# A change to a kernel

A Trainium2 kernel in raw Bass. Each change is traced through the code before it is run; then its result is given, and at the end why.

## The inputs

From the reference program:

~~~python
kernel_name = 'mk_pixart_resid_d2_seqx_r4_68aa6a'
~~~

The reference program's inputs, by name, type and shape:

~~~text
x: float32 [16, 256, 256]
cond_1024: float32 [16, 256]
ctx_1024: float32 [16, 256, 256]
L0_xcond_W: float32 [256, 256]
L0_xcond_U: float32 [256, 256]
L0_ffn_Win: float32 [256, 64]
L0_ffn_bin_: float32 [64]
L0_ffn_W1: float32 [64, 16]
L0_ffn_b1: float32 [64, 16]
L0_ffn_W2: float32 [64, 16]
L0_ffn_b2: float32 [64]
L0_ffn_Wout: float32 [64, 256]
L0_ffn_bout: float32 [256]
L1_xcond_attn1_wq: float32 [256, 1024]
L1_xcond_attn1_wk: float32 [256, 1024]
L1_xcond_attn1_wv: float32 [256, 1024]
L1_xcond_attn1_wo: float32 [1024, 256]
L1_xcond_attn1_bo: float32 [256]
L1_xcond_attn2_wq: float32 [256, 1024]
L1_xcond_attn2_wk: float32 [256, 1024]
L1_xcond_attn2_wv: float32 [256, 1024]
L1_xcond_attn2_wo: float32 [1024, 256]
L1_xcond_attn2_bo: float32 [256]
L1_xcond_ff_w1: float32 [256, 2048]
L1_xcond_ff_b1: float32 [2048]
L1_xcond_ff_w2: float32 [1024, 256]
L1_xcond_ff_b2: float32 [256]
L1_xcond_norm1_w: float32 [256, 512]
L1_xcond_norm1_b: float32 [512]
L1_xcond_norm2_w: float32 [256, 512]
L1_xcond_norm2_b: float32 [512]
L1_xcond_norm3_w: float32 [256, 512]
L1_xcond_norm3_b: float32 [512]
L1_ffn_router_w: float32 [8, 256]
L1_ffn_wg: float32 [8, 256, 1024]
L1_ffn_wu: float32 [8, 256, 1024]
L1_ffn_wd: float32 [8, 1024, 256]
~~~

## The kernel

This version passes the check below. Parts that the changes do not touch are left out, as marked.

~~~python
from contextlib import ExitStack, contextmanager
import concourse.bass as bass
from concourse import mybir
ALU = mybir.AluOpType
ACT = mybir.ActivationFunctionType
AX = mybir.AxisListType
F32 = mybir.dt.float32
F32R = mybir.dt.float32r
U32 = mybir.dt.uint32
BF16 = mybir.dt.bfloat16
P = 128
class Tally:
# ... lines 13 to 15 left out
    def next(self, more=1):
        self.n += more
        return self.base + self.n
# ... lines 19 to 22 left out
    before = [(t, t.base, t.n) for t in tallies]
# ... lines 24 to 32 left out
def build(nc, x_in, cond_in, ctx_in, L0W, L0U, Win, bin_, W1, b1, W2, b2, Wout, bout,
          wq1, wk1, wv1, wo1, bo1, wq2, wk2, wv2, wo2, bo2, ffw1, ffb1, ffw2, ffb2,
          n1w, n1b, n2w, n2b, n3w, n3b, router_w, wg, wu, wd, out):
    B, S, D = x_in.shape
    DK = D // P
    BT = S // P
    GB = 2
# ... lines 40 to 50 left out
    E = router_w.shape[0]
    NFE = wg.shape[2] // P
    CAP = int(1.25 * B * S / E)
    ET = CAP // P
    EH = CAP // 2
# ... lines 56 to 60 left out
    ROW = D + E
# ... lines 62 to 66 left out
    with ExitStack() as ctx:
# ... lines 68 to 71 left out
        bank = [ctx.enter_context(nc.psum_tensor(f"bank{i}", [P, 512], F32)) for i in range(8)]
# ... lines 73 to 83 left out
        ident = sb("ident", [P, P])
# ... lines 85 to 113 left out
        def carve(tensor, sizes):
            at, views = 0, []
# ... lines 116 to 133 left out
        def as_f32(ap):
            return ap.bitcast(F32)
# ... lines 136 to 187 left out
        raw_hi = sem("raw_hi")
# ... lines 189 to 201 left out
        raw = [t[:, :, :].rearrange("p t d -> p (t d)") for t in (xg, z, hat, ctx_nat)]
# ... lines 203 to 214 left out
        pieces = []
# ... lines 216 to 250 left out
        def turned_ctx(act, g, k):
            act.wait_ge(ctx_turned, DK * g + k + 1)
            act.activation(ctxT[:, k, :], bank[6][:, :], ACT.Copy).then_inc(ctx_saved, 1)
# ... lines 254 to 263 left out
        def front_sp(sp):
# ... lines 265 to 272 left out
            sp.dma_start(fac2_dram.rearrange("w b d -> b w d"), as_f32(row_parts)).then_inc(rows_moved, 16)
            sp.wait_ge(rows_moved, 16)
            sp.dma_start(as_f32(fac_rows), fac2_dram.rearrange("w b d -> w (b d)")).then_inc(rows_moved, 16)
# ... lines 276 to 279 left out
            def store_cut(i):
                sp.wait_ge(tile_cut, i + 1)
                sp.dma_start(cut_tiles[IN_FRONT[i]], as_f32(cut_flat[i % CR])).then_inc(tile_stored[i % CR], 16)
                if i + RT < len(IN_FRONT):
                    load_raw(i + RT)
            def load_piece(j):
                src = pieces[j][0]
                dst = staged[j] if len(src.shape) == 2 else staged[j].rearrange("p (h n) -> p h n", h=4)
                sp.dma_start(dst, src).then_inc(raw_in[j % 4], 16)
# ... lines 289 to 335 left out
        def front_pool(pool):
            pool.memset(ident[:, :], 0.0).then_inc(const_set, 1)
# ... lines 338 to 352 left out
            for g in range(G):
                if g + 2 < G:
                    power(g + 2)
                for i in cuts_of[g]:
                    pool.wait_ge(cut_hi, i + 1)
                    hi, lo = cut_parts(i)
                    lo_of(pool, lo, raw_tile[i % RT], hi, tile_cut)
                if 2 <= g < EARLY + 2:
                    j = g - 2
                    pool.wait_ge(raw_hi, j + 1)
                    lo_of(pool, pieces[j][2], staged[j], pieces[j][1], raw_lo)
        def front_act(act):
            def turned(g):
                act.wait_ge(tr_done, 2 * (g + 1))
                act.activation(nT[:, 1, :], bank[1][:, :], ACT.Copy).then_inc(hT_saved, 1)
            def tile_hi(i):
# ... lines 369 to 371 left out
                act.activation(cut_parts(i)[0], raw_tile[i % RT], ACT.Copy).then_inc(cut_hi, 1)
            def piece_hi(j):
# ... lines 374 to 377 left out
                act.activation(pieces[j][1], staged[j], ACT.Copy).then_inc(raw_hi, 1)
# ... lines 379 to 383 left out
            for g in range(G):
# ... lines 385 to 393 left out
                for b in range(GB):
                    act.wait_ge(s_done, GB * g + b + 1)
                    act.activation(attn[:, (GT * g + b * DK) * D:(GT * g + (b + 1) * DK) * D], bank[4 + b][:, :],
                                   ACT.Copy).then_inc(s_saved, 1)
# ... lines 398 to 407 left out
        def front_pe(pe):
# ... lines 409 to 434 left out
            def biases(g):
                for b in range(GB):
                    at = (GB * g + b) * D
# ... lines 438 to 472 left out
            pe.transpose(bank[7][:, 0:BIASES], bias_rows, ident[0:BIASES, 0:BIASES]).then_inc(emb_done, 1)
# ... lines 474 to 490 left out
        def piece_lo(dve, j):
            dve.wait_ge(raw_hi, j + 1)
            dve.tensor_tensor(pieces[j][2], staged[j], as_f32(pieces[j][1]), ALU.subtract).then_inc(raw_lo, 1)
# ... lines 494 to 501 left out
        def front_dve(dve):
# ... lines 503 to 510 left out
            def apply(g):
                dve.wait_ge(rstd_ready, g + 1)
                for t in range(GT):
                    dve.tensor_scalar(hat[:, t, :], xbuf[g % 2][:, t, :], aggr[:, t, 0:1], rstd[:, t:t + 1], ALU.subtract,
# ... lines 515 to 534 left out
            dve.tensor_tensor(row_parts[:, 1, :], bank[7][0:B, 0:D], as_f32(row_parts[:, 0, :]), ALU.subtract).then_inc(rows_hi, 1)
# ... lines 536 to 548 left out
            for k in range(DK):
                for c in range(PAIRS):
                    dve.tensor_tensor(attn_pair(k, c), attn_pair(k, c), col_k[k].unsqueeze(1).to_broadcast([P, 2, D]),
                                      ALU.subtract).then_inc(shifted, 1)
# ... lines 553 to 562 left out
            for i in LATE:
                dve.wait_ge(cut_hi, i + 1)
                hi, lo = cut_parts(i)
                dve.tensor_tensor(lo, raw_tile[i % RT], as_f32(hi), ALU.subtract).then_inc(tile_cut, 1)
# ... lines 567 to 636 left out
        RINGS = 4
# ... lines 638 to 676 left out
        inverted = sem("inverted")
        w_stored = sem("w_stored")
        slots_ready = sem("slots_ready")
        expert_cut = carve(parts, [2 * DK * NFE * P] * 2 + [NFE * D] * 2 + [DK * CAP] * 2 + [NFE * CAP] * 2)
        gu_p, down_p, xT_p, act_p = (expert_cut[2 * i:2 * i + 2] for i in range(4))
        first_cut = sem("first_cut")
        PIECE = 1024
        first = [(w[0, k * P:(k + 1) * P, :], *(part[:, (n * DK + k) * PIECE:(n * DK + k + 1) * PIECE] for part in gu_p))
                 for n, w in enumerate((wg, wu)) for k in range(DK)]
        (prob, eqm, cand, oh1, oh2, wm, memb, ge, keep, first_t, by_e, run, turned, iota_e, slot_e, tmp, tmp2, iota100,
         ex, less_t) = [c.rearrange("p (t e) -> p t e", t=NT) for c in carve(arena, [NT * E] * 20)]
        INT = mybir.dt.int32
        xg2 = flat(xgs[1])
        expert_i = xg2[:, 0:NT * E].bitcast(INT).rearrange("p (t e) -> p t e", t=NT)
        token_i = xg2[:, 256:256 + NT].bitcast(INT)
        token_f = xg2[:, 288:288 + NT]
        top_p, top_w = (xg2[:, 320 + 64 * i:384 + 64 * i].rearrange("p (c t) -> p c t", c=2) for i in two)
        by_token = xg2[:, 448:448 + 4 * NT].rearrange("p (c t) -> p c t", c=4)
        thr, part, room = (xg2[:, 576 + E * i:576 + E * (i + 1)] for i in range(3))
        thr_q, flag_q, passed, *_ = (xg2[:, 600 + i:601 + i] for i in range(8))
# ... lines 697 to 704 left out
        SPARE_T = (CAP + P) // P
# ... lines 706 to 728 left out
        assert P % E == 0 and NT * E % P == 0
# ... lines 730 to 744 left out
        LEAPS = (32, 8, 2)
        QUARTERINGS = 11
        COUNTS = len(LEAPS) + 1 + QUARTERINGS + 1
# ... lines 748 to 753 left out
        def routing_constants(dve):
# ... lines 755 to 761 left out
            dve.tensor_scalar(tile_b, token_f, token_f[:, 0:1], 1.0 / P, ALU.subtract, ALU.mult)
            dve.tensor_scalar(next_p, token_f[:, 0:1], 1.0, None, ALU.add)
            dve.tensor_tensor(less, upper[:, :], ones[:, :], ALU.subtract)
            dve.memset(first_t, 1.0).then_inc(consts_set, 1)
            dve.tensor_reduce(pick, ident[:, :].rearrange("p (a b) -> p b a", b=E), AX.X, ALU.add).then_inc(consts_set, 1)
# ... lines 767 to 769 left out
            for i, leap in enumerate(LEAPS[1:] + (1,)):
# ... lines 771 to 779 left out
        with nc.Block() as block:
            @block.sync
            def _(sp):
                def load_tile(n):
# ... lines 784 to 794 left out
                    if n in FRESH:
                        dst = fresh_raw(n).rearrange("p (w k n) -> p w k n", w=2, k=DK)
                        if n == FRESH[0]:
                            sp.wait_ge(raw_lo, len(pieces))
# ... lines 799 to 802 left out
                        for w, cols in enumerate(raw_sources(i)):
                            sp.dma_start(dst[:, w], cols).then_inc(rawt_loaded[fresh_at(n) % RT], 16)
                    else:
                        sp.dma_start(as_f32(tile_flat[n % NR]), cut_tiles[i]).then_inc(tile_loaded[n % NR], 16)
                def tile_of(r):
                    return (r // (2 * HP)) * HP + r % HP if r < SL else 2 * HP + (r - SL) % NF
                def store_fresh(n):
                    p = fresh_at(n)
                    sp.wait_ge(tile_cut, p + 1)
                    sp.dma_start(cut_tiles[tile_of(n)], as_f32(tile_flat[n % NR])).then_inc(tile_stored[p % CR], 16)
# ... lines 813 to 850 left out
            def _(pool):
                mine = []
                var, ve, xe = (Tally(mine) for _ in range(3))
                def power(r):
                    pool.wait_ge(varB_ready, var.next())
                    pool.tensor_scalar(veps[:, r], aggr[:, r, 1], EPS, None, ALU.add).then_inc(veps_ready, 1)
                    pool.wait_ge(veps_ready, ve.next())
                    pool.tensor_tensor(rstd[:, r], veps[:, r], minus_half[:, r], ALU.pow).then_inc(rstdB_ready, 1)
                every = slice(0, GT)
                def lane_slice(l):
                    return slice(BT * l, BT * (l + 1))
                def add_bias(dst, src, n):
                    tiles = dst.shape[1]
                    return pool.tensor_tensor(dst, src, bias_bc[:, n, :].unsqueeze(1).to_broadcast([P, tiles, D]), ALU.add)
                def ctx_lo(g):
                    for k in range(DK):
                        pool.wait_ge(ctx_hi, DK * g + k + 1)
                        pool.tensor_tensor(ctx_p[1][:, k, :], ctxT[:, k, :], as_f32(ctx_p[0][:, k, :]),
                                           ALU.subtract).then_inc(ctx_cut, 1)
# ... lines 870 to 875 left out
                def x2_power():
                    for l in two:
                        r, n = lane_slice(l), slice(GT + BT * l, GT + BT * (l + 1))
                        pool.wait_ge(varB_ready, var.next())
                        pool.tensor_scalar(x2_var[:, n], x2_aggr[:, r, 1], 1.0 + EPS, EPS * EPS, ALU.mult,
                                           ALU.add).then_inc(x2_veps_ready, 1)
                        pool.wait_ge(x2_veps_ready, xe.next())
                        pool.tensor_tensor(x2_rstd[:, n], x2_var[:, n], minus_half[:, 0:BT], ALU.pow).then_inc(x2_scaled, 1)
                def x2_apply(g):
                    pool.tensor_scalar(x2_var[:, 0:GT], x2_aggr[:, :, 1], EPS, None, ALU.add).then_inc(x2_veps_ready, 1)
                    pool.wait_ge(x2_veps_ready, xe.next())
                    pool.tensor_tensor(x2_rstd[:, 0:GT], x2_var[:, 0:GT], minus_half[:, :], ALU.pow).then_inc(x2_veps_ready, 1)
                    pool.wait_ge(x2_veps_ready, xe.next())
                    for t in range(GT):
                        last = pool.tensor_scalar(hat[:, t, :], xgs[g % 2][:, t, :], x2_aggr[:, t, 0:1], x2_rstd[:, t:t + 1],
                                                  ALU.subtract, ALU.mult)
                    last.then_inc(hat_started, 1)
                def fresh_lo(n):
                    p, (hi, lo) = fresh_at(n), fresh_parts(n)
                    pool.wait_ge(tile_cut, p)
                    pool.wait_ge(cut_hi, p + 1)
                    lo_of(pool, lo, fresh_raw(n), hi, tile_cut)
# ... lines 898 to 933 left out
                pool.wait_ge(raw_lo, len(pieces))
# ... lines 935 to 939 left out
            def _(act):
                def hi_ctx(g):
                    for k in range(DK):
                        act.wait_ge(ctx_saved, DK * g + k + 1)
                        act.activation(ctx_p[0][:, k, :], ctxT[:, k, :], ACT.Copy).then_inc(ctx_hi, 1)
                def turned_x1(g, l):
                    act.wait_ge(x1_turned, 2 * g + l + 1)
                    act.activation(nTB[:, :, l * S:(l + 1) * S], bank[7][:, :].rearrange("p (k n) -> p k n", k=DK),
                                   ACT.Copy).then_inc(x1T_saved, 1)
                def turned_x3(g, k, b):
                    act.wait_ge(x3_turned, DK * g + k + 1)
                    act.activation(nT3[:, k, :], bank[b][:, :], ACT.Copy).then_inc(x3T_saved, 1)
# ... lines 952 to 968 left out
                def gated_hi_of(g, u):
                    act.wait_ge(gated_sum, UNITS * g + u + 1)
                    act.activation(gated_p[u % RINGS][0], bank[up_bank(u)][:, 0:S], ACT.Copy).then_inc(gated_hi, 1)
# ... lines 972 to 974 left out
                def lane_hi(n, l, b):
                    act.wait_ge(modulated, n)
                    act.activation(h_p[0][:, :, l * S:(l + 1) * S], bank[b][:, :].rearrange("p (k n) -> p k n", k=DK),
                                   ACT.Copy).then_inc(h_hi_ready, 1)
                def save_qk(g, s):
# ... lines 980 to 982 left out
                    act.activation(qk_p[N % 2][0][:, S:2 * S], b[:, S:2 * S], ACT.Copy).then_inc(qk_hi, 1)
                def exps(g, s, u):
                    N = SL * g + s
# ... lines 986 to 990 left out
                def save_pT(g, s, u):
                    act.wait_ge(pT_done, 2 * (SL * g + s) + u + 1)
                    act.activation(pT[u][:, :, :], bank[2 + u][:, :].rearrange("p (k q) -> p k q", k=BT),
                                   ACT.Copy).then_inc(pT_saved, 1)
                def save_v(g, s):
                    act.wait_ge(v_done, (SL - 1) * g + s + 2)
                    act.activation(v_at[(s // 2 + 1) % 2][:, s % 2, :], bank[5][:, 0:2 * P], ACT.Copy).then_inc(v_ready, 1)
                def o_hi(g, s):
                    act.wait_ge(o_done, SL * g + s + 1)
                    act.activation(o_p[0], bank[5][:, S:2 * S], ACT.Copy).then_inc(o_hi_ready, 1)
                def fresh_hi(n):
                    p, (hi, lo) = fresh_at(n), fresh_parts(n)
                    act.wait_ge(rawt_loaded[p % RT], 32 * (p // RT + 1))
                    act.activation(hi, fresh_raw(n), ACT.Copy).then_inc(cut_hi, 1)
# ... lines 1005 to 1050 left out
                def begin(g):
                    save_qk(g, 0)
                    act.wait_ge(v_done, (SL - 1) * g + 1)
                    act.activation(v_at[0][:, :, :], bank[3][:, :].rearrange("p (t n) -> p t n", t=BT),
                                   ACT.Copy).then_inc(v_ready, 1)
# ... lines 1056 to 1102 left out
            def _(pe):
                def l0_out(g, l):
# ... lines 1105 to 1109 left out
                    for t in range(BT):
                        for k in range(DK):
                            at = ((GB * g + l) * DK + k) * D
# ... lines 1113 to 1154 left out
                def turn_lane(l, src, into):
                    turn_one(l, src, into).then_inc(lane_turned, 1)
# ... lines 1157 to 1186 left out
                def proj_v(m, t, b, o):
                    q, pairs = divmod(m, HP // 2)
                    a, at = q // 2, lane_of(q) * S + t * P
# ... lines 1190 to 1195 left out
                def scores(g, s):
                    N = SL * g + s
# ... lines 1198 to 1235 left out
                def slot(g, s):
                    N = SL * g + s
# ... lines 1238 to 1373 left out
            def _(dve):
# ... lines 1375 to 1378 left out
                def stats_of(tiles, src):
                    for t in tiles:
                        dve.bn_stats(stats[:, t, :], src(t)).then_inc(ln_own, 1)
                    dve.wait_ge(ln_own, own.next(len(tiles)))
# ... lines 1383 to 1385 left out
                def apply_to(tiles, src, dst, normed):
                    dve.wait_ge(rstdB_ready, rs.next())
# ... lines 1388 to 1390 left out
                def add_lane(l, dst, src):
                    part = dst[:, l * BT:(l + 1) * BT, :].rearrange("p t d -> p (t d)")
                    dve.tensor_tensor(part, part, src[:, :], ALU.add).then_inc(z_own, 1)
# ... lines 1394 to 1397 left out
                def modulate(n, norm, b, batch):
                    dve.wait_ge(lane_turned, n)
                    for k in range(DK):
                        part = bank[b][:, k * S:(k + 1) * S]
# ... lines 1402 to 1404 left out
                def lane_lo(n, l, b):
                    dve.wait_ge(h_hi_ready, n)
                    cols = slice(l * S, (l + 1) * S)
                    dve.tensor_tensor(h_p[1][:, :, cols], bank[b][:, :].rearrange("p (k n) -> p k n", k=DK),
                                      as_f32(h_p[0][:, :, cols]), ALU.subtract).then_inc(h_ready, 1)
# ... lines 1410 to 1424 left out
                def o_lo(N):
                    dve.wait_ge(o_hi_ready, N + 1)
                    dve.tensor_tensor(o_p[1], bank[5][:, S:2 * S], as_f32(o_p[0]), ALU.subtract).then_inc(o_ready, 1)
                def qk_lo(g, s):
                    N, b = SL * g + s, qk_bank(s)
                    dve.wait_ge(qk_hi, N + 1)
                    hi, lo = qk_p[N % 2]
                    dve.scalar_tensor_tensor(lo[:, 0:S], b[:, 0:S], SCALE, as_f32(hi[:, 0:S]), ALU.mult, ALU.subtract)
                    dve.tensor_tensor(lo[:, S:2 * S], b[:, S:2 * S], as_f32(hi[:, S:2 * S]),
                                      ALU.subtract).then_inc(qk_ready, 1)
# ... lines 1435 to 1464 left out
                def slot(g, s):
                    N = SL * g + s
# ... lines 1467 to 1488 left out
                    if g == 0 and s + 4 in FRESH[HP // 2:]:
# ... lines 1490 to 1492 left out
                        dve.tensor_tensor(lo, fresh_raw(s + 4), as_f32(hi), ALU.subtract).then_inc(tile_cut, 1)
                    if q:
                        turn_step(g, q - 1, j)
                    else:
# ... lines 1497 to 1508 left out
                        elif j == 4 and g:
                            dve.wait_ge(rstdB_ready, rs.next())
# ... lines 1511 to 1540 left out
                def x3_aggr():
                    dve.wait_ge(ln_own, own.next(GT))
# ... lines 1543 to 1548 left out
                def add_x1(g, l):
# ... lines 1550 to 1552 left out
                    part = xgs[g % 2][:, l * BT:(l + 1) * BT, :].rearrange("p t d -> p (t d)")
                    dve.tensor_tensor(part, part, bank[x1_bank(g, l)][:, :], ALU.add).then_inc(x1_added, 1)
# ... lines 1555 to 1564 left out
                def x2_stats(g, l):
# ... lines 1566 to 1568 left out
                    dve.wait_ge(ln_own, own.next(BT))
# ... lines 1570 to 1582 left out
                def first_norm(g, l):
                    dve.wait_ge(x2_scaled, 2 * g + l + 1)
                    for t in lane_tiles(l):
                        last = dve.tensor_scalar(ctx_nat[:, t, :], xgs[g % 2][:, t, :], x2_aggr[:, t, 0:1],
                                                 x2_rstd[:, GT + t:GT + t + 1], ALU.subtract, ALU.mult)
                    last.then_inc(first_normed, 1)
                def gated(g, u):
                    f = u % NF
                    dve.wait_ge(gelu_ready, UNITS * g + u + 1)
                    part = bank[up_bank(u)][:, 0:S]
                    dve.scalar_tensor_tensor(part, part, ffb1_sb[:, f:f + 1], gelu[u % 2], ALU.add,
                                             ALU.mult).then_inc(gated_sum, 1)
                def gated_lo(g, u):
                    hi, lo = gated_p[u % RINGS]
                    dve.wait_ge(gated_hi, UNITS * g + u + 1)
                    dve.tensor_tensor(lo, bank[up_bank(u)][:, 0:S], as_f32(hi), ALU.subtract).then_inc(gated_ready, 1)
# ... lines 1599 to 1697 left out
                for j in range(EARLY + 3, len(pieces)):
# ... lines 1699 to 1713 left out
        with nc.Block() as block:
            @block.sync
            def _(sp):
                for j, (src, _, _) in enumerate(first):
                    sp.dma_start(raw[j], src).then_inc(raw_in[j], 16)
# ... lines 1719 to 1722 left out
            def _(act):
                act.wait_ge(shifted_lg, 1)
                act.activation(ex, tmp, ACT.Exp).then_inc(act_routed, 1)
                for j, (_, hi, _) in enumerate(first):
                    act.wait_ge(raw_in[j], 16 * (len(pieces[j::4]) + 1))
                    act.activation(hi, raw[j], ACT.Copy).then_inc(raw_hi, 1)
                for c in range(2):
                    act.wait_ge(place_ready, placed_at(c * NT // BATCH) - 1)
                    act.activation(at_block[:, c * NT:(c + 1) * NT, 0, :], hot, ACT.Copy,
                                   scale=next_p).then_inc(act_routed, 1)
            @block.tensor
            def _(pe):
                pe.wait_ge(found, WEIGHED)
                for j in range(TURNED):
                    last = pe.transpose(bank[4][:, j * P:(j + 1) * P],
                                        wm.rearrange("p t e -> p (t e)")[:, j * P:(j + 1) * P], ident[:, :])
                last.then_inc(turned_r, 1)
                for n in range(COUNTS):
# ... lines 1741 to 1743 left out
                pe.transpose(bank[5][:, 0:P], thr_q[:, 0:1].to_broadcast([P, P]), ident[:, :]).then_inc(turned_r, 1)
                pe.wait_ge(found, PARTS)
                pe.matmul(bank[6][:, 0:E], ones[:, :], part[:, :], start=True, stop=True).then_inc(turned_r, 1)
                for n, mask in enumerate((eqm, keep)):
# ... lines 1748 to 1767 left out
            def _(dve):
# ... lines 1769 to 1773 left out
                lmax, lsum, lrec, first = (by_token[:, i, :] for i in range(4))
                link(dve.tensor_reduce(lmax, logits[:, :, :], AX.X, ALU.max))
                dve.tensor_tensor(tmp, logits[:, :, :], over_e(lmax), ALU.subtract).then_inc(shifted_lg, 1)
# ... lines 1777 to 1780 left out
                for c, (p, onehot) in enumerate(((prob, oh1), (tmp2, oh2))):
# ... lines 1782 to 1786 left out
                    link(dve.tensor_reduce(first, cand, AX.X, ALU.min))
                    link(dve.tensor_tensor(onehot, iota_e, over_e(first), ALU.is_equal))
# ... lines 1789 to 1794 left out
                dve.tensor_tensor(tmp, oh1, over_e(top_w[:, 0, :]), ALU.mult)
                link(dve.tensor_tensor(tmp2, oh2, over_e(top_w[:, 1, :]), ALU.mult))
                link(dve.tensor_tensor(weight_e, tmp, tmp2, ALU.add))
                link(dve.scalar_tensor_tensor(tmp, weight_e, TINY, weight_e, ALU.is_ge, ALU.mult))
                dve.scalar_tensor_tensor(wm, memb, -1.0, tmp, ALU.add, ALU.add).then_inc(found, 1)
                dve.wait_ge(turned_r, WEIGHED)
                link(dve.tensor_copy(wm_turned, bank[4][:, 0:NT * E]))
                counts = [0]
                def count(js):
                    for j in js:
                        last = dve.tensor_scalar(at_least[j], wm_turned, trial[:, j:j + 1], 0.0, ALU.is_ge, ALU.add,
                                                 accum_out=counted_here[:, j:j + 1])
                    last.then_inc(part_q_ready, 1)
                    counts[0] += 1
                def counted_of(js):
                    dve.wait_ge(counted_q, counts[0])
                    return bank[(counts[0] - 1) % 2][:, js[0]:js[-1] + 1]
                link(dve.memset(counted_here, 0.0))
                for i, js in enumerate((range(0, 4), range(1, 4), range(1, 4), range(1, 2))):
                    n = slice(js[-1] + 1 - len(js) if i else 1, js[-1] + 1)
                    count(js)
                    link(dve.tensor_copy(chosen[:, 0:1], trial[:, 0:1]))
                    got = counted_of(js)
                    if i == 0:
                        dve.tensor_scalar(flag_q, got[:, 0:1], float(CAP), 1.0, ALU.is_ge, ALU.mult)
                        got = got[:, 1:4]
                    link(dve.scalar_tensor_tensor(chosen[:, n], got, float(CAP), trial[:, n], ALU.is_ge, ALU.mult))
# ... lines 1822 to 1826 left out
                for i in range(QUARTERINGS + 1):
# ... lines 1828 to 1833 left out
                        link(dve.tensor_scalar(base[:, 0:3], then[:, 0:3], thr_q, None, ALU.add))
                    link(dve.tensor_scalar(chosen[:, 0:len(js)], counted_of(js), float(CAP), 0.0, ALU.is_ge, ALU.add,
                                           accum_out=passed))
                    if not last:
                        dve.scalar_tensor_tensor(trial[:, 0:3], now[:, 0:1].to_broadcast([P, 3]), passed, base[:, 0:3],
                                                 ALU.mult, ALU.add)
                    link(dve.scalar_tensor_tensor(thr_q, now[:, 0:1], passed, thr_q, ALU.mult, ALU.add))
                dve.tensor_tensor(thr_q[:, :], thr_q[:, :], flag_q[:, :], ALU.mult).then_inc(found, 1)
                dve.wait_ge(turned_r, THRESHOLDS)
                link(dve.tensor_copy(thr[:, :], bank[5][:, 0:E]))
                link(dve.tensor_tensor(ge, wm, over_t(thr[:, :]), ALU.is_gt))
                dve.tensor_reduce(part[:, :], ge.rearrange("p t e -> p e t"), AX.X, ALU.add).then_inc(found, 1)
                dve.wait_ge(turned_r, PARTS)
                dve.tensor_scalar(room[:, :], bank[6][:, 0:E], -1.0, float(CAP), ALU.mult, ALU.add)
                def rank_of(n):
                    dve.tensor_tensor_scan(run.rearrange("p t e -> p (t e)"), first_t.rearrange("p t e -> p (t e)"),
# ... lines 1850 to 1859 left out
                link(dve.scalar_tensor_tensor(slot_e, iota_e, float(CAP), rank, ALU.mult, ALU.add))
# ... lines 1861 to 1866 left out
                for c, onehot in enumerate((oh1, oh2)):
# ... lines 1868 to 1877 left out
                for c in range(2):
                    mine = slice(c * NT, (c + 1) * NT)
# ... lines 1880 to 1900 left out
                dve.scalar_tensor_tensor(empty.rearrange("p (e t) -> p e t", e=E), in_tile.rearrange("p (e t) -> p e t", e=E), 0.0,
                                         spare.unsqueeze(2).to_broadcast([P, E, ET]), ALU.is_equal, ALU.mult)
# ... lines 1903 to 1905 left out
        x_in_e = [sem(f"x_in_e{t}") for t in range(ET)]
# ... lines 1907 to 1912 left out
        turned_e = sem("turned_e")
        xT_hi = sem("xT_hi")
        xT_cut = sem("xT_cut")
# ... lines 1916 to 1922 left out
        eo_added = sem("eo_added")
        raw_gu, raw_down, x_e = carve(attn, [4 * PIECE, 2 * PIECE, ET * ROW])
        x_e = x_e.rearrange("p (t d) -> p t d", t=ET)
        RING_U = 3
        silu = [flat(z)[:, r * EH:(r + 1) * EH] for r in range(RING_U)]
        eo_tile = [hat[:, t, :] if t < GT else ctx_nat[:, t - GT, :] for t in range(ET)]
        GATE, UP = (0, 1, 4), (2, 3, 5)
        DOWN = (7, 0, 1, 2, 3)
        TURN = ((4, 0, 512), (5, 512, 512), (6, 1024, DK * CAP - 1024))
        assert ET == len(DOWN) and DK * CAP > 1024
        UPS = 2 * NFE
        def saved_at(e, t):
            return (eo_saved[1], ET // 2 * e + t // 2 + 1) if t % 2 else (eo_saved[0], (ET + 1) // 2 * e + t // 2 + 1)
        def piece(t, j):
            return t[:, j * PIECE:(j + 1) * PIECE]
        with nc.Block() as block:
            @block.sync
            def _(sp):
                sources = (wg.rearrange("e (k p) n -> p (e k) n", p=P), wu.rearrange("e (k p) n -> p (e k) n", p=P),
                           wd.rearrange("e (f p) n -> p (e f) n", p=P))
                def load_gu(e):
                    for n in range(2):
                        sp.dma_start(raw_gu[:, n * 2 * PIECE:(n + 1) * 2 * PIECE].rearrange("p (k n) -> p k n", k=DK),
# ... lines 1946 to 1950 left out
                load_gu(1)
                for e in range(1, E):
                    if e > 1:
                        sp.wait_ge(gu_cut, 4 * (e - 1))
                        load_gu(e)
                    sp.wait_ge(down_cut, e)
                    load_down(e)
            @block.gpsimd
            def _(pool):
                def gather(e):
                    for t in range(ET):
                        n = e * ET + t
                        pool.indirect_dma_start(x_e[:, t, :], None, x3n_dram[:, :],
                                                bass.IndirectOffsetOnAxis(ap=slot_token[:, n:n + 1], axis=0)).then_inc(x_in_e[t], 16)
                def take_weights(e):
                    for t in range(ET):
                        pool.wait_ge(x_in_e[t], 16 * (e + 1))
                    pool.tensor_scalar(slot_weight[:, e * ET:(e + 1) * ET], x_e[:, :, D + e], 0.0, None,
                                       ALU.add).then_inc(w_taken, 1)
                    pool.wait_ge(w_taken, e + 1)
                def scatter(e):
                    for t in range(ET):
                        n = e * ET + t
                        if n:
                            pool.wait_ge(eo_added, 16 * n)
                        pool.wait_ge(*saved_at(e, t))
                        pool.indirect_dma_start(out_rows, bass.IndirectOffsetOnAxis(ap=slot_token[:, n:n + 1], axis=0),
                                                eo_tile[t], None, compute_op=ALU.add).then_inc(eo_added, 16)
                def cut_next(e):
                    for j in (1, 3):
                        pool.wait_ge(gu_hi, 4 * e + j + 1)
                        pool.tensor_tensor(piece(gu_p[1], j), piece(raw_gu, j), as_f32(piece(gu_p[0], j)),
                                           ALU.subtract).then_inc(gu_cut, 1)
                    pool.wait_ge(turned_e, e + 2)
                    take_weights(e + 1)
                    if e + 2 < E:
                        gather(e + 2)
                    cut_down(e + 1)
                def cut_down(e):
                    pool.wait_ge(down_loaded, 16 * (e + 1))
                    if e:
                        pool.wait_ge(down_done, ET * e)
                    pool.tensor_tensor(down_p[0], raw_down, ones[:, 0:1].to_broadcast([P, NFE * D]), ALU.mult).then_inc(down_hi, 1)
                    pool.wait_ge(down_hi, e + 1)
                    pool.tensor_tensor(down_p[1], raw_down, as_f32(down_p[0]), ALU.subtract).then_inc(down_cut, 1)
                pool.wait_ge(w_stored, 16)
                gather(0)
                cut_down(0)
                pool.wait_ge(turned_e, 1)
                take_weights(0)
                gather(1)
                for e in range(E - 1):
                    cut_next(e)
                    scatter(e)
                scatter(E - 1)
                pool.wait_ge(eo_added, 16 * ET * E)
            @block.scalar
            def _(act):
                mine = []
                tu, up, ap_, gl, dn = (Tally(mine) for _ in range(5))
                def hi_xT():
                    act.wait_ge(turned_e, tu.next())
                    for b, o, n in TURN:
                        act.activation(xT_p[0][:, o:o + n], bank[b][:, 0:n], ACT.Copy).then_inc(xT_hi, 1)
                def expert(e, more):
                    for u in range(UPS):
                        f, h, r = u // 2, u % 2, u % RING_U
                        act.wait_ge(up_done, up.next())
                        act.activation(silu[r], bank[GATE[r]][:, 0:EH], ACT.Silu).then_inc(silu_ready, 1)
                        act.wait_ge(act_product, ap_.next())
                        o = f * CAP + h * EH
                        act.activation(act_p[0][:, o:o + EH], bank[UP[r]][:, 0:EH], ACT.Copy).then_inc(act_hi, 1)
                    if more:
                        act.wait_ge(gu_loaded, gl.next(32))
                        for j in range(4):
                            act.activation(piece(gu_p[0], j), piece(raw_gu, j), ACT.Copy).then_inc(gu_hi, 1)
                        hi_xT()
                    act.wait_ge(w_taken, e + 1)
                    if e:
                        act.wait_ge(eo_added, 16 * ET * e)
                    for t in (1, 3):
                        act.wait_ge(down_done, dn.next(2))
                        act.activation(eo_tile[t], bank[DOWN[t]][:, 0:D], ACT.Copy,
                                       scale=slot_weight[:, e * ET + t:e * ET + t + 1]).then_inc(eo_saved[1], 1)
                    dn.next()
# ... lines 2036 to 2039 left out
            def _(pe):
                mine = []
                xl, xc, gc, dc, ac = (Tally(mine) for _ in range(5))
                def turn():
                    n = xl.next(16)
                    for t in range(ET):
                        pe.wait_ge(x_in_e[t], n)
                        for k in range(DK):
                            c = k * ET + t
                            last = pe.transpose(bank[4 + c // 4][:, (c % 4) * P:(c % 4 + 1) * P], x_e[:, t, k * P:(k + 1) * P],
                                                ident[:, :])
                    last.then_inc(turned_e, 1)
                def expert(e, cut_here, more):
                    if cut_here:
                        pe.wait_ge(gu_cut, gc.next(4))
                    else:
                        pe.wait_ge(first_cut, len(first))
                    pe.wait_ge(xT_cut, xc.next(3))
                    if e:
                        for t in (ET - 2, ET - 1):
                            pe.wait_ge(*saved_at(e - 1, t))
                    for u in range(UPS):
                        f, h, r = u // 2, u % 2, u % RING_U
                        if u >= RING_U:
                            pe.wait_ge(act_cut, ac.next())
                        for n, b in ((0, GATE[r]), (1, UP[r])):
                            for k in range(DK):
                                for m, (i, j) in enumerate(PASSES):
                                    o = (n * DK + k) * PIECE + f * P
                                    last = pe.matmul(bank[b][:, 0:EH], gu_p[i][:, o:o + P],
                                                     xT_p[j][:, k * CAP + h * EH:k * CAP + (h + 1) * EH],
                                                     start=(k == 0 and m == 0), stop=(k == DK - 1 and m == 2))
                        last.then_inc(up_done, 1)
                    for t in range(ET):
                        if t == 0:
                            pe.wait_ge(act_cut, ac.next())
                            pe.wait_ge(down_cut, dc.next())
                        for f in range(NFE):
                            if t == 0 and f == NFE - 1:
                                pe.wait_ge(act_cut, ac.next(2))
                            for m, (i, j) in enumerate(PASSES):
                                o = f * CAP + t * P
                                last = pe.matmul(bank[DOWN[t]][:, 0:D], act_p[i][:, o:o + P],
# ... lines 2083 to 2087 left out
                turn()
                for e in range(E):
                    expert(e, e > 0, e < E - 1)
            @block.vector
            def _(dve):
                mine = []
                xh, sl, ah, gh, dn = (Tally(mine) for _ in range(5))
                def lo_xT():
                    for b, o, n in TURN:
                        dve.wait_ge(xT_hi, xh.next())
                        dve.tensor_tensor(xT_p[1][:, o:o + n], bank[b][:, 0:n], as_f32(xT_p[0][:, o:o + n]),
                                          ALU.subtract).then_inc(xT_cut, 1)
                def expert(e, more):
                    for u in range(UPS):
                        f, h, r = u // 2, u % 2, u % RING_U
                        dve.wait_ge(silu_ready, sl.next())
                        up = bank[UP[r]][:, 0:EH]
                        dve.tensor_tensor(up, up, silu[r], ALU.mult).then_inc(act_product, 1)
                        dve.wait_ge(act_hi, ah.next())
                        o = f * CAP + h * EH
                        dve.tensor_tensor(act_p[1][:, o:o + EH], up, as_f32(act_p[0][:, o:o + EH]),
                                          ALU.subtract).then_inc(act_cut, 1)
                    if more:
                        for j in (0, 2):
                            dve.wait_ge(gu_hi, gh.next(1 if j == 0 else 2))
                            dve.tensor_tensor(piece(gu_p[1], j), piece(raw_gu, j), as_f32(piece(gu_p[0], j)),
                                              ALU.subtract).then_inc(gu_cut, 1)
                        gh.next()
                        lo_xT()
                    dve.wait_ge(w_taken, e + 1)
                    if e:
                        dve.wait_ge(eo_added, 16 * ET * e)
                    for t in (0, 2, 4):
                        dve.wait_ge(down_done, dn.next(2 if t else 1))
                        n = e * ET + t
                        dve.tensor_scalar(eo_tile[t], bank[DOWN[t]][:, 0:D], slot_weight[:, n:n + 1], None,
                                          ALU.mult).then_inc(eo_saved[0], 1)
                dve.wait_ge(raw_hi, len(pieces) + len(first))
                for j, (_, hi, lo) in enumerate(first):
                    dve.tensor_tensor(lo, raw[j], as_f32(hi), ALU.subtract).then_inc(first_cut, 1)
                lo_xT()
                for e in range(E):
                    expert(e, e < E - 1)
_INS = ['x', 'cond_1024', 'ctx_1024', 'L0_xcond_W', 'L0_xcond_U', 'L0_ffn_Win', 'L0_ffn_bin_', 'L0_ffn_W1',
        'L0_ffn_b1', 'L0_ffn_W2', 'L0_ffn_b2', 'L0_ffn_Wout', 'L0_ffn_bout', 'L1_xcond_attn1_wq',
        'L1_xcond_attn1_wk', 'L1_xcond_attn1_wv', 'L1_xcond_attn1_wo', 'L1_xcond_attn1_bo', 'L1_xcond_attn2_wq',
        'L1_xcond_attn2_wk', 'L1_xcond_attn2_wv', 'L1_xcond_attn2_wo', 'L1_xcond_attn2_bo', 'L1_xcond_ff_w1',
# ... lines 2135 to 2147 left out
    args.append(nc.dram_tensor("out_dram", inputs["x"].shape, F32, kind="ExternalOutput").ap())
# ... lines 2149 to 2151 left out
~~~

## The check

Each version is built for the chip and then run in the instruction-level simulator with its race detector on. The run must end, and the outputs must be finite and agree with the reference within bounds. A version can fail by a data race, a semaphore race, a deadlock, NaN or inf, wrong values, a read of memory that it has not written, or a refusal by the build. The simulator fills memory that was never written with NaN and refuses most reads of bytes that still belong to an earlier tile.

## Change 1, to the kernel above

~~~diff
--- before.py
+++ after.py
@@ -1971,8 +1971,8 @@
                 def scatter(e):
                     for t in range(ET):
                         n = e * ET + t
-                        if n:
-                            pool.wait_ge(eo_added, 16 * n)
+                        if e and t == 0:
+                            pool.wait_ge(eo_added, 16 * ET * e)
                         pool.wait_ge(*saved_at(e, t))
                         pool.indirect_dma_start(out_rows, bass.IndirectOffsetOnAxis(ap=slot_token[:, n:n + 1], axis=0),
                                                 eo_tile[t], None, compute_op=ALU.add).then_inc(eo_added, 16)
~~~

### Trace

1. The diff has one hunk, in `scatter(e)` on the gpsimd queue. The guard `if n: pool.wait_ge(eo_added, 16 * n)` becomes `if e and t == 0: pool.wait_ge(eo_added, 16 * ET * e)`. It touches the semaphore `eo_added`, the DRAM destination `out_rows`, the offsets `slot_token[:, n:n+1]` and the sources `eo_tile[t]`. Shapes, banks and engines stay as they were.

2. Values: `assert ET == len(DOWN)` gives ET = 5, so `CAP = ET * P` tokens is at least 640.
 Old waits for e = 0 were none, 16, 32, 48, 64; for e = 1 they were 80, 96, 112, 128, 144.
 New waits for e = 0: none at all. For e = 1: 80 at t = 0, nothing for t = 1..4. For the last expert E-1: 80(E-1) at t = 0 only.

3. Can a wait on `eo_added` now be met by the wrong increments? Five DMAs of one expert, each adding 16, may be in flight on one semaphore. The waits that remain are at 80e in `scatter`, at `16 * ET * e` on act and dve, and `16 * ET * E` at the end of the pool program. Before each of them is met, the scatters issued number exactly 5e: expert e's t = 0 is issued only after 80e. So 80e requires every increment of experts 0..e-1, whatever their order. No intermediate value is waited for, so the counting closes.

4. Are the sources safe? `eo_tile[t]` is written for expert e by dve (t = 0, 2, 4) and act (t = 1, 3) after `wait_ge(eo_added, 16 * ET * e)`, which needs all of expert e-1's scatters. The read side is `pool.wait_ge(*saved_at(e, t))`: for e = 0, t = 0, 2, 4 wait `eo_saved[0]` at 1, 2, 3 and t = 1, 3 wait `eo_saved[1]` at 1, 2. For e = 1 these are 4, 5, 6 and 3, 4. Those waits are kept, so `eo_tile` is ordered both ways.

5. Can the new guard block? For e = 1, t = 0 it needs 80, which scatter(0) delivers without any further wait on `eo_added`. `cut_next(1)` precedes scatter(1) as before. No cycle appears.

6. What orders the five DMAs of one expert against each other on `out_rows`? Trip e = 0: t = 0 is issued after `eo_saved[0]` reaches 1, t = 1 after `eo_saved[1]` reaches 1. Neither wait says that the t = 0 DMA has completed. Every one has `compute_op=ALU.add`, so it reads and writes `out_rows`.
 The Trainium skill's DMA page says that two DMAs through the same engine or queue are not ordered, that nothing orders DMAs across the 16 engines, and that an accumulating DMA beside another access of the same bytes must wait for the earlier DMA's semaphore. Shared issue from gpsimd therefore does not close it.

7. Could disjoint rows close it? Slots come from `slot_e = iota_e * CAP + rank`, so a token kept by expert e holds one slot in it, and filled slots of one expert would name different rows. Empty slots are another matter: `empty` is `(in_tile == 0) * spare.unsqueeze(2).to_broadcast([P, E, ET])`, so for one partition and expert the same spare value serves all ET tiles. Two empty slots on one partition in tiles 3 and 4, say, would then name one row in two concurrent adds. Whether any expert is short of 640 tokens depends on the data, and the lines that define `spare` and turn `empty` into `slot_token` are left out. By the printed lines, disjointness is not guaranteed.

8. The destination operand is all of `out_rows`, with rows taken from a run-time table. A detector that records the operand's extent sees five unordered read-modify-writes of one DRAM tensor; one that records exact rows sees a conflict only through the empty slots of step 7. The Trainium skill does not say which applies.

9. Would values go wrong first? Real tokens meet one add per expert, and experts remain separated by the 80e wait, so sums of filled slots hold. A lost add on an empty slot's row depends on its weight and on `spare`, both out of sight.

10. Weighing: semaphores, sources and progress close. The open place is the set of accumulating scatters of one expert on `out_rows`, with t = 1 able to start while t = 0 is still in flight, from the first expert on. The forecast is a data race on DRAM. The remaining chance of passing lies in exact-row tracking with every expert full.

Verdict before the run: it fails with a data race (chance of passing: 34 in 100).

### Result

The version failed with a data race.

~~~text
RaceCondition: Single-core race (core 0)
READ(out_dram) without proper synchronization with prior op WRITE(out_dram) that updates eo_added to 112, but this READ only waited on eo_added >= 80. Both are SDMA packets (numbered per (queue, engine) ring, over the whole run, in the order their producers registered them): prior is packet #26 on SWDGE queue 0 (qPoolDynamic) engine 12; current is packet #27 on SWDGE queue 0 (qPoolDynamic) engine 12: same ring (engine 12), but no packet from #26 up to (not including) #27 carries DMB, and a bit on the later packet itself orders nothing before it. Remedy: DMB on the earlier packet (or one betwee [cut]
Prior Instruction I-33625 :  PL DMACopy out=[dt.float32@out_dram_set:[[256, 4096], [1, 256]]] in=[dt.float32@hat_set+256:[[1024, 128], [1, 256]], dt.uint32@slot_token_set+6:[[40, 128], [1, 1]], R[Pool_last_index_33623]] queue=qPoolDynamic mode=Copy oob_is_err=True cce_op=AluOpType.add single_packet=False ant_dge_precooked=False  update:S[eo_added]+=16
Current Instruction I-33629 :  PL DMACopy out=[dt.float32@out_dram_set:[[256, 4096], [1, 256]]] in=[dt.float32@hat_set+512:[[1024, 128], [1, 256]], dt.uint32@slot_token_set+7:[[40, 128], [1, 1]], R[Pool_last_index_33627]] queue=qPoolDynamic mode=Copy oob_is_err=True cce_op=AluOpType.add single_packet=False ant_dge_precooked=False  update:S[eo_added]+=16
~~~

## Why change 1 failed

Another version passed the same check. Against the failing version (the hunks that bear on the fault; 10 others are left out):

~~~diff
--- before.py
+++ after.py
@@ -1971,8 +1988,8 @@
                 def scatter(e):
                     for t in range(ET):
                         n = e * ET + t
-                        if e and t == 0:
-                            pool.wait_ge(eo_added, 16 * ET * e)
+                        if n:
+                            pool.wait_ge(eo_added, 16 * n)
                         pool.wait_ge(*saved_at(e, t))
                         pool.indirect_dma_start(out_rows, bass.IndirectOffsetOnAxis(ap=slot_token[:, n:n + 1], axis=0),
                                                 eo_tile[t], None, compute_op=ALU.add).then_inc(eo_added, 16)
~~~

The message reports two accumulating scatters of one expert. In the prior, `hat_set+256` and `slot_token_set+6` are t = 1 and n = 6, so e = 1 with ET = 5. In the current, `hat_set+512` and `slot_token_set+7` are t = 2 and n = 7. The seventh DMA raises `eo_added` to 7 × 16 = 112, but the changed guard `if e and t == 0` made the queue wait only for 16 × 5 × 1 = 80. `saved_at` orders the source tile, not the destination. The message's rule decides the case: packets #26 and #27 share a ring, but no packet from #26 up to #27 carries DMB, so nothing orders the read after the write.

The printed hunk restores `if n: pool.wait_ge(eo_added, 16 * n)`, which is 112 before n = 7. That is a real cure: each add lands before the next is issued.

The DMA page of the Trainium skill agrees that one queue does not order DMAs, and says that accumulates on the same bytes lose writes. Whether a chip would be harmed here is unclear: the printed `out` names all 4096 rows, while `slot_token` picks the rows, and the lines that fill it are left out. A chip was not run. Why no pair of the first expert, nor n = 5 with n = 6, is reported first is not shown either.

The trace in hindsight. The forecast was right, and for the right cause. Step 6 decided it: accumulating DMAs issued from one queue with no completion wait between them. Recounted from step 2: the waits at e = 1 were 80, 96, 112, 128, 144 and became 80 alone, which the message's "only waited on eo_added >= 80" confirms. Step 10's "from the first expert on" follows from the code, but the message neither confirms nor refutes it: it names only n = 6 and n = 7, in expert 1. Step 7 rests on left-out lines (`spare`, `slot_token`), as it says. The doubt of step 8, whole extent or exact rows, is settled for exact rows by which pair is reported first: a record of the whole extent would have met n = 0 with n = 1, just as unordered, before n = 6 with n = 7.

To carry over. When a change thins the waits between accumulating scatters that may name the same row of one DRAM tensor, check that each scatter still waits for the full completion count of the one before, since sharing a queue does not order their read-modify-writes.
